# Per-batch Q/K projections with a three-way context load, and a later placement of second-norm work in the FFN loop

A Trainium2 kernel in raw Bass, reviewed for correctness before it was run.

## The reference

~~~python
import numpy as np
import jax
import jax.numpy as jnp
def _softmax(x, axis=-1):
    return jax.nn.softmax(x, axis=axis)
def _gelu(x):
    return jax.nn.gelu(x, approximate=True)
def _silu(x):
    return jax.nn.silu(x)
def _sigmoid(x):
    return jax.nn.sigmoid(x)
def _layernorm(x, axis=-1, eps=1e-05):
    m = jnp.mean(x, axis=axis, keepdims=True)
    v = jnp.var(x, axis=axis, keepdims=True)
    return (x - m) / jnp.sqrt(v + eps)
def _scatter_add(tgt, idx, src, axis=0):
    return tgt.at[idx].add(src)
def _segment_sum(src, seg, n):
    return jax.ops.segment_sum(src, seg, n)
kernel_name = 'mk_flamingo_gated_d1_seqx_r8_7c5b67'
def setup_inputs(seed: int=0):
    np.random.seed(seed)
    _w = jnp.asarray
    def _rec_inputs():
        import jax
        import jax.numpy as jnp
        _rk = jax.random.key(seed)
        x = 7.22e-05 + 1 * jax.random.normal(jax.random.fold_in(_rk, 1), (4, 256, 256), jnp.float32)
        _lenS = 256 - jax.random.randint(jax.random.fold_in(_rk, 7), (4,), 0, max(1, 256 // 4) + 1, jnp.int32)
        _lenS2 = 256 - jax.random.randint(jax.random.fold_in(_rk, 8), (4,), 0, max(1, 256 // 4) + 1, jnp.int32)
        _ctx_1024P = jax.random.normal(jax.random.fold_in(_rk, 11), (4, 16, 128), jnp.float32)
        _ctx_1024c = jax.random.dirichlet(jax.random.fold_in(_rk, 511), 0.3 * jnp.ones((16,), jnp.float32), (4, 256))
        _ctx_1024t = jnp.einsum('bsk,bkd->bsd', _ctx_1024c, _ctx_1024P)
        _ctx_1024t = _ctx_1024t * jax.lax.rsqrt(jnp.mean(jnp.square(_ctx_1024t)) + 1e-12) * 0.953939
        ctx_1024 = 2.81802e-05 + 1.00001 * (_ctx_1024t + 0.3 * jax.random.normal(jax.random.fold_in(_rk, 611), (4, 256, 128), jnp.float32))
        _g = jax.random.normal(jax.random.fold_in(_rk, 9001), (2, 1), jnp.float32)
        _g = jnp.sign(_g) * jnp.maximum(jnp.abs(_g), 1.0) + (_g == 0) * 1.0
        g_xattn = _g[0]
        g_ffn = _g[1]
        return (x, ctx_1024, g_xattn, g_ffn)
    x, ctx_1024, g_xattn, g_ffn = _rec_inputs()
    def _L0_xattn_setup():
        import jax, jax.numpy as jnp
        import numpy as np
        key = jax.random.key(seed)
        ks = jax.random.split(key, 6)
        B, L, N, C, D = (8, 64, 256, 128, 128)
        return {'teacher_logits': jax.random.normal(ks[0], (B, L, N), dtype=jnp.float32), 'teacher_features': jax.random.normal(ks[1], (B, N, C), dtype=jnp.float32), 'Wq': jax.random.normal(ks[2], (D, C), dtype=jnp.float32) * (1.0 / np.sqrt(C)), 'bq': jnp.zeros((D,), dtype=jnp.float32), 'Wk': jax.random.normal(ks[3], (D, C), dtype=jnp.float32) * (1.0 / np.sqrt(C)), 'bk': jnp.zeros((D,), dtype=jnp.float32)}
    _L0_xattn_all = _L0_xattn_setup()
    _L0_xattn_in = {k: v for k, v in _L0_xattn_all.items() if k in ('Wq', 'bq', 'Wk', 'bk')}
    del _L0_xattn_all
    def _L0_ffn_setup():
        import jax, jax.numpy as jnp
        import numpy as np
        BF16 = jnp.bfloat16
        E4M3 = jnp.float8_e4m3fn
        FEATURES = 256
        HIDDEN = 1024
        B, S = (4, 256)
        def _qdot(x, w, out_dtype=BF16):
            return jnp.dot(x.astype(E4M3), w.astype(E4M3), preferred_element_type=out_dtype)
        key = jax.random.key(seed)
        k1, k2, k3 = jax.random.split(key, 3)
        x = jax.random.normal(k1, (B, S, FEATURES), dtype=BF16)
        w_gating = jax.random.normal(k2, (2, FEATURES, HIDDEN), dtype=jnp.float32) / np.sqrt(FEATURES)
        w_linear = jax.random.normal(k3, (HIDDEN, FEATURES), dtype=jnp.float32) / np.sqrt(HIDDEN)
        return {'x': x, 'w_gating': w_gating, 'w_linear': w_linear}
    _L0_ffn_all = _L0_ffn_setup()
    _L0_ffn_in = {k: v for k, v in _L0_ffn_all.items() if k in ('w_gating', 'w_linear')}
    del _L0_ffn_all
    return {'x': x, 'ctx_1024': ctx_1024, 'g_xattn': g_xattn, 'g_ffn': g_ffn, 'L0_xattn_Wq': _L0_xattn_in['Wq'], 'L0_xattn_bq': _L0_xattn_in['bq'], 'L0_xattn_Wk': _L0_xattn_in['Wk'], 'L0_xattn_bk': _L0_xattn_in['bk'], 'L0_ffn_w_gating': _L0_ffn_in['w_gating'], 'L0_ffn_w_linear': _L0_ffn_in['w_linear']}
def reference(x, ctx_1024, g_xattn, g_ffn, L0_xattn_Wq, L0_xattn_bq, L0_xattn_Wk, L0_xattn_bk, L0_ffn_w_gating, L0_ffn_w_linear):
    import jax
    import jax.numpy as jnp
    def _L0_xattn_ref(teacher_logits, teacher_features, Wq, bq, Wk, bk):
        import jax, jax.numpy as jnp
        import numpy as np
        query = jnp.einsum('bnc,dc->bnd', teacher_features, Wq) + bq
        key = jnp.einsum('bnc,dc->bnd', teacher_features, Wk) + bk
        energy = jnp.einsum('bnd,bmd->bnm', query, key)
        attention = jax.nn.softmax(energy, axis=-1)
        x_m = jnp.einsum('bln,bmn->blm', teacher_logits, attention)
        return x_m
    def _L0_ffn_ref(x, w_gating, w_linear):
        import jax, jax.numpy as jnp
        import numpy as np
        BF16 = jnp.bfloat16
        E4M3 = jnp.float8_e4m3fn
        FEATURES = 256
        HIDDEN = 1024
        B, S = (4, 256)
        def _qdot(x, w, out_dtype=BF16):
            return jnp.dot(x.astype(E4M3), w.astype(E4M3), preferred_element_type=out_dtype)
        ff_gate = _qdot(x, w_gating[0])
        gate_value = jax.nn.gelu(ff_gate)
        ff1 = _qdot(x, w_gating[1])
        activations = gate_value * ff1
        outputs = _qdot(activations, w_linear)
        return outputs
    x = x + jnp.tanh(g_xattn[0]) * _L0_xattn_ref(_layernorm(x, axis=-1), ctx_1024, L0_xattn_Wq, L0_xattn_bq, L0_xattn_Wk, L0_xattn_bk)
    x = x + jnp.tanh(g_ffn[0]) * _L0_ffn_ref(_layernorm(x, axis=-1), L0_ffn_w_gating, L0_ffn_w_linear)
    return x
_drawn_inputs = setup_inputs
def setup_inputs(seed=0):
    import zlib
    import numpy as np
    out = dict(_drawn_inputs(seed))
    spreads = {'L0_xattn_bq': (0.0, 0.1), 'L0_xattn_bk': (0.0, 0.1)}
    factors = {}
    for name, (base, spread) in spreads.items():
        noise = np.random.default_rng([zlib.crc32(name.encode()), seed]).standard_normal(out[name].shape)
        drawn = base * np.exp(spread * noise) if base else spread * noise
        out[name] = jnp.asarray(drawn.astype(out[name].dtype))
    for name, factor in factors.items():
        out[name] = (out[name] * factor).astype(out[name].dtype)
    return out
~~~

## The kernel before

This version passed the check below.

~~~python
from contextlib import ExitStack
import concourse.bass as bass
from concourse import mybir
F32 = mybir.dt.float32
F16 = mybir.dt.float16
BF16 = mybir.dt.bfloat16
FP8 = mybir.dt.float8e4
U16 = mybir.dt.uint16
I32 = mybir.dt.int32
ALU = mybir.AluOpType
ACT = mybir.ActivationFunctionType
AX_X = mybir.AxisListType.X
P = 128
ACT_SCALE = 2.0 ** -8
ROUND_TO_E4M3 = 1.5 * 2.0 ** 30
WL_SLOPE = 2.0 ** 20 - 4
WL_OFFSET = 2.0 ** 14
def flamingo_block(nc, params, ctxT, x, xT, w_gating, w_linear, out):
    B, _, LT, D = x.shape
    KC, L = xT.shape[2], xT.shape[3]
    C = ctxT.shape[0]
    NWG, _, _, _, WCOLS = w_gating.shape
    HT = w_linear.shape[1]
    assert L == LT * P and D == KC * P and C == P and 2 * L == 512
    JC = WCOLS // P
    GB = 2
    G = B // GB
    TOK = GB * L
    TT = TOK // P
    LAG = 2
    EPS = 1e-5
    WLC = 1
    WARM_UP = 6
    X_AFTER = (1, 3)
    ctx = ExitStack()
    with ctx:
        def sb(name, shape, dt):
            return ctx.enter_context(nc.sbuf_tensor(name, shape, dt))
        def sem(name):
            return ctx.enter_context(nc.semaphore(name))
        par = sb("par", [P, params.shape[1]], F32)
        wqT, wkT = par[:, 0:P], par[:, P:2 * P]
        bq, bk = par[:, 2 * P:2 * P + 1], par[:, 2 * P + 1:2 * P + 2]
        gates = par[:, 2 * P + 2:2 * P + 4]
        cT = sb("cT", [P, B * L], F32)
        x_sb = sb("x_sb", [P, B, LT, D], F32)
        xT_sb = sb("xT_sb", [P, B, KC, L], F32)
        wg8 = sb("wg8", [P, NWG, KC, 2, WCOLS], FP8)
        wl32 = sb("wl32", [P, HT, D], F32)
        wl_exp = sb("wl_exp", [P, HT, D], F32)
        wl_big = sb("wl_big", [P, HT, D], F32)
        wl_sum = sb("wl_sum", [P, HT, D], F32)
        wl_q = sb("wl_q", [P, HT, D], BF16)
        idle = sb("idle", [P, TOK], BF16)
        table = sb("table", [P, 1], F32)
        ident = sb("ident", [P, P], F32)
        neg_half = sb("neg_half", [P, B, LT], F32)
        tg = sb("tg", [P, 2], F32)
        ntg = sb("ntg", [P, 1], F32)
        yscale = sb("yscale", [P, 1], F32)
        qT = sb("qT", [P, B * L], F32)
        kT = sb("kT", [P, B * L], F32)
        nmax = sb("nmax", [P, B, LT], F32)
        esum = sb("esum", [P, B, LT], F32)
        rsum = sb("rsum", [P, B, LT], F32)
        e = sb("e", [P, B, LT, L], F32)
        attn = sb("attn", [P, B, LT, L], F32)
        attnT = sb("attnT", [P, B, KC, D], F32)
        st1 = sb("st1", [P, B, LT, 6], F32)
        mv1 = sb("mv1", [P, B, LT, 2], F32)
        ve1 = sb("ve1", [P, B, LT], F32)
        r1 = sb("r1", [P, B, LT], F32)
        s1 = sb("s1", [P, B, LT], F32)
        nr1 = sb("nr1", [P, B, LT], F32)
        nms1 = sb("nms1", [P, B, LT], F32)
        xs = sb("xs", [P, B, LT, D], F32)
        x2 = sb("x2", [P, B, LT, D], F32)
        st2 = sb("st2", [P, B, LT, 6], F32)
        mv2 = sb("mv2", [P, B, LT, 2], F32)
        ve2 = sb("ve2", [P, B, LT], F32)
        r2 = sb("r2", [P, B, LT], F32)
        xh = sb("xh", [P, B, LT, D], F32)
        xq = sb("xq", [P, B // GB, KC, TOK], FP8)
        gl = sb("gl", [P, 2, TOK], BF16)
        ap = sb("ap", [P, 2, TOK], F16)
        aq = sb("aq", [P, 4, TOK], F16)
        yo = sb("yo", [P, B, LT, D], F32)
        bank = [ctx.enter_context(nc.psum_tensor(f"bank{i}", [P, 512], F32)) for i in range(8)]
        def halves(t):
            return t[:, :].rearrange("p (a c) -> p a c", a=2)
        proj = bank[0:2]
        enrg = bank[2:6]
        turn_b = [bank[6], bank[1]]
        pv_b = [bank[7], bank[0]]
        gate_b = bank[2:4]
        up_b = bank[4:6]
        y_b = [bank[0:2], bank[6:8]]
        def x2_bank(b):
            return turn_b[1 if b == 1 else 0]
        s_par = sem("s_par")
        s_ctx = [sem(f"s_ctx{h}") for h in range(2)]
        s_x = [sem(f"s_x{b}") for b in range(B)]
        s_xT = [sem(f"s_xT{b}") for b in range(B)]
        s_wg = [sem(f"s_wg{c}") for c in range(NWG)]
        s_wl = [sem(f"s_wl{h}") for h in range(2)]
        ident_zero = sem("ident_zero")
        ident_ready = sem("ident_ready")
        consts_ready = sem("consts_ready")
        gates_ready = sem("gates_ready")
        yscale_ready = sem("yscale_ready")
        idle_ready = sem("idle_ready")
        ntg_ready = sem("ntg_ready")
        q_done = sem("q_done")
        k_done = sem("k_done")
        q_ready = sem("q_ready")
        k_ready = [sem(f"k_ready{h}") for h in range(2)]
        energy_done = sem("energy_done")
        max_ready = sem("max_ready")
        exp_ready = sem("exp_ready")
        rsum_ready = sem("rsum_ready")
        attn_ready = sem("attn_ready")
        pool_attn_ready = sem("pool_attn_ready")
        attn_turned = sem("attn_turned")
        attnT_ready = sem("attnT_ready")
        pv_done = sem("pv_done")
        st1_ready = sem("st1_ready")
        mv1_ready = sem("mv1_ready")
        ve1_ready = sem("ve1_ready")
        r1_ready = sem("r1_ready")
        nr1_ready = sem("nr1_ready")
        s1_ready = sem("s1_ready")
        nms1_ready = sem("nms1_ready")
        xs_ready = sem("xs_ready")
        x2_ready = sem("x2_ready")
        st2_ready = sem("st2_ready")
        mv2_ready = sem("mv2_ready")
        ve2_ready = sem("ve2_ready")
        wl_exp_ready = sem("wl_exp_ready")
        wl_big_ready = sem("wl_big_ready")
        wl_sum_ready = sem("wl_sum_ready")
        wl_q_ready = sem("wl_q_ready")
        r2_ready = sem("r2_ready")
        xh_ready = sem("xh_ready")
        xh_turned = sem("xh_turned")
        xq_ready = sem("xq_ready")
        gate_done = sem("gate_done")
        up_done = sem("up_done")
        gelu_ready = sem("gelu_ready")
        prod_ready = sem("prod_ready")
        aq_ready = sem("aq_ready")
        ffn2_done = sem("ffn2_done")
        y_ready = sem("y_ready")
        s_out = sem("s_out")
        block = ctx.enter_context(nc.Block())
        @block.sync
        def _(sp):
            sp.dma_start(cT[:, 0:TOK], ctxT[:, 0:TOK]).then_inc(s_ctx[0], 16)
            sp.dma_start(cT[:, TOK:2 * TOK], ctxT[:, TOK:2 * TOK]).then_inc(s_ctx[1], 16)
            for b in range(B):
                sp.dma_start(x_sb[:, b], x[b]).then_inc(s_x[b], 16)
            def load_w_linear(h):
                half = slice(h * HT // 2, (h + 1) * HT // 2)
                sp.dma_start(wl32[:, half], w_linear[:, half]).then_inc(s_wl[h], 16)
            load_w_linear(0)
            for b in range(B):
                sp.dma_start(xT_sb[:, b], xT[b]).then_inc(s_xT[b], 16)
            load_w_linear(1)
            for b in range(B):
                sp.wait_ge(y_ready, b + 1)
                sp.dma_start(out[b], yo[:, b]).then_inc(s_out, 16)
            sp.wait_ge(s_out, 16 * B)
        @block.gpsimd
        def _(pool):
            nc.gpsimd.memset(neg_half[:, :, :], -0.5).then_inc(consts_ready, 1)
            nc.gpsimd.memset(ident[:, :], 0.0).then_inc(ident_zero, 1)
            pool.wait_ge(ident_zero, 1)
            nc.gpsimd.affine_select(out=ident[:, :], in_=ident[:, :], compare_op=ALU.not_equal, fill=1.0,
                                    base=0, pattern=[[-1, P]], channel_multiplier=1).then_inc(ident_ready, 1)
            def load_w_gating(c):
                pool.dma_start(wg8[:, c], w_gating[c]).then_inc(s_wg[c], 16)
            def shift_x(b):
                pool.wait_ge(nms1_ready, 1)
                for t in range(LT):
                    nc.gpsimd.tensor_scalar(xs[:, b, t], x_sb[:, b, t], 1.0, nms1[:, b, t:t + 1], ALU.mult,
                                            ALU.add).then_inc(xs_ready, 1)
            def normalise(b):
                pool.wait_ge(exp_ready, LT * (b + 1))
                pool.wait_ge(rsum_ready, b + 1)
                for t in range(LT):
                    nc.gpsimd.tensor_scalar(attn[:, b, t], e[:, b, t], rsum[:, b, t:t + 1], 1.0, ALU.mult,
                                            ALU.mult).then_inc(pool_attn_ready, 1)
            def scales1():
                pool.wait_ge(mv1_ready, LT * B)
                nc.gpsimd.tensor_scalar(ve1[:, :, :], mv1[:, :, :, 1], EPS, None, ALU.add).then_inc(ve1_ready, 1)
                pool.wait_ge(ve1_ready, 1)
                nc.gpsimd.tensor_tensor(r1[:, :, :], ve1[:, :, :], neg_half[:, :, :], ALU.pow).then_inc(r1_ready, 1)
                pool.wait_ge(r1_ready, 1)
                pool.wait_ge(ntg_ready, 1)
                nc.gpsimd.tensor_scalar(nr1[:, :, :], r1[:, :, :], ntg[:, 0:1], None, ALU.mult).then_inc(nr1_ready, 1)
                nc.gpsimd.tensor_scalar(s1[:, :, :], r1[:, :, :], tg[:, 0:1], None, ALU.mult).then_inc(s1_ready, 1)
                pool.wait_ge(nr1_ready, 1)
                nc.gpsimd.tensor_tensor(nms1[:, :, :], nr1[:, :, :], mv1[:, :, :, 0], ALU.mult).then_inc(nms1_ready, 1)
            def scales2(b):
                pool.wait_ge(mv2_ready, LT * (b + 1))
                nc.gpsimd.tensor_scalar(ve2[:, b], mv2[:, b, :, 1], EPS, None, ALU.add).then_inc(ve2_ready, 1)
                pool.wait_ge(ve2_ready, b + 1)
                nc.gpsimd.tensor_tensor(r2[:, b], ve2[:, b], neg_half[:, 0], ALU.pow).then_inc(r2_ready, 1)
            def round_wl(c):
                q = slice(c * WLC, (c + 1) * WLC)
                flat = lambda t: t[:, q].rearrange("p j d -> p (j d)")
                pool.wait_ge(wl_exp_ready, 2 * c * WLC // HT + 1)
                nc.gpsimd.tensor_scalar(flat(wl_big), flat(wl_exp), WL_SLOPE, WL_OFFSET, ALU.mult,
                                        ALU.add).then_inc(wl_big_ready, 1)
                pool.wait_ge(wl_big_ready, c + 1)
                nc.gpsimd.tensor_tensor(flat(wl_sum), flat(wl_big), flat(wl32), ALU.add).then_inc(wl_sum_ready, 1)
                pool.wait_ge(wl_sum_ready, c + 1)
                nc.gpsimd.tensor_tensor(flat(wl_q), flat(wl_sum), flat(wl_big), ALU.subtract).then_inc(wl_q_ready, 1)
            pool.wait_ge(consts_ready, 1)
            pool.wait_ge(s_x[0], 16)
            for c in range(NWG):
                load_w_gating(c)
            scales1()
            shift_x(0)
            round_wl(0)
            normalise(2)
            shift_x(1)
            normalise(3)
            shift_x(2)
            scales2(0)
            shift_x(3)
            scales2(1)
            round_wl(1)
            scales2(2)
            round_wl(2)
            scales2(3)
            for c in range(3, HT // WLC):
                round_wl(c)
        @block.scalar
        def _(act):
            act.dma_start(par[:, :], params).then_inc(s_par, 16)
            act.wait_ge(s_par, 16)
            nc.scalar.activation(tg[:, :], gates, ACT.Tanh).then_inc(gates_ready, 1)
            def q_out(h):
                act.wait_ge(q_done, h + 1)
                nc.scalar.activation(qT[:, h * TOK:(h + 1) * TOK], proj[0][:, :], ACT.Identity,
                                     bias=bq).then_inc(q_ready, 1)
            def k_out():
                act.wait_ge(k_done, 1)
                nc.scalar.activation(kT[:, 0:TOK], proj[1][:, :], ACT.Identity, bias=bk).then_inc(k_ready[0], 1)
            def exps(b):
                act.wait_ge(max_ready, b + 1)
                for t in range(LT):
                    nc.scalar.activation(e[:, b, t], halves(enrg[b])[:, t], ACT.Exp,
                                         bias=nmax[:, b, t:t + 1],
                                         accum_out=esum[:, b, t:t + 1]).then_inc(exp_ready, 1)
            def attn_out(b):
                act.wait_ge(attn_turned, b + 1)
                nc.scalar.copy(attnT[:, b].rearrange("p k d -> p (k d)"), turn_b[b % 2][:, :]).then_inc(attnT_ready, 1)
            def xq_out(b):
                act.wait_ge(xh_turned, b + 1)
                g, o = b // GB, (b % GB) * L
                nc.scalar.activation(xq[:, g, :, o:o + L], halves(x2_bank(b)), ACT.Copy,
                                     saturate=False).then_inc(xq_ready, 1)
            def gelu(n):
                act.wait_ge(gate_done, n + 1)
                if n >= 2:
                    act.wait_ge(prod_ready, n - 1)
                nc.scalar.activation(gl[:, n % 2], gate_b[n % 2][:, :], ACT.Gelu_apprx_tanh).then_inc(gelu_ready, 1)
            q_out(0)
            k_out()
            q_out(1)
            exps(0)
            exps(1)
            attn_out(0)
            exps(2)
            attn_out(1)
            exps(3)
            nc.scalar.activation(table[:, :], tg[:, 0:1], ACT.Gelu_apprx_tanh)
            attn_out(2)
            attn_out(3)
            xq_out(0)
            xq_out(1)
            for n in range(G * HT):
                gelu(n)
                if n == X_AFTER[0]:
                    xq_out(2)
                if n == X_AFTER[1]:
                    xq_out(3)
        @block.vector
        def _(dve):
            def k_out():
                dve.wait_ge(k_done, 2)
                nc.vector.tensor_scalar(kT[:, TOK:2 * TOK], proj[1][:, :], bk, None, ALU.add).then_inc(k_ready[1], 1)
            def stats1(b):
                dve.wait_ge(s_x[b], 16)
                for t in range(LT):
                    nc.vector.bn_stats(st1[:, b, t], x_sb[:, b, t]).then_inc(st1_ready, 1)
                for t in range(LT):
                    dve.wait_ge(st1_ready, LT * b + t + 1)
                    nc.vector.bn_aggr(mv1[:, b, t], st1[:, b, t]).then_inc(mv1_ready, 1)
            def row_max(b):
                dve.wait_ge(energy_done, b + 1)
                nc.vector.tensor_reduce(nmax[:, b], halves(enrg[b]), AX_X, ALU.max,
                                        negate=True).then_inc(max_ready, 1)
            def invert_sum(b):
                dve.wait_ge(exp_ready, LT * (b + 1))
                nc.vector.reciprocal(rsum[:, b], esum[:, b]).then_inc(rsum_ready, 1)
            def normalise(b):
                invert_sum(b)
                dve.wait_ge(rsum_ready, b + 1)
                for t in range(LT):
                    nc.vector.tensor_scalar(attn[:, b, t], e[:, b, t], rsum[:, b, t:t + 1], None,
                                            ALU.mult).then_inc(attn_ready, 1)
            def add_attention(b):
                dve.wait_ge(pv_done, b + 1)
                dve.wait_ge(s1_ready, 1)
                dve.wait_ge(xs_ready, LT * (b + 1))
                for t in range(LT):
                    nc.vector.scalar_tensor_tensor(x2[:, b, t], halves(pv_b[b % 2])[:, t], s1[:, b, t:t + 1], xs[:, b, t],
                                                   ALU.mult, ALU.add).then_inc(x2_ready, 1)
                for t in range(LT):
                    dve.wait_ge(x2_ready, LT * b + t + 1)
                    nc.vector.bn_stats(st2[:, b, t], x2[:, b, t]).then_inc(st2_ready, 1)
                for t in range(LT):
                    dve.wait_ge(st2_ready, LT * b + t + 1)
                    nc.vector.bn_aggr(mv2[:, b, t], st2[:, b, t]).then_inc(mv2_ready, 1)
            def norm2(b):
                dve.wait_ge(r2_ready, b + 1)
                for t in range(LT):
                    nc.vector.tensor_scalar(xh[:, b, t], x2[:, b, t], mv2[:, b, t, 0:1], r2[:, b, t:t + 1],
                                            ALU.subtract, ALU.mult).then_inc(xh_ready, 1)
            def wl_exponents(h):
                dve.wait_ge(s_wl[h], 16)
                half = slice(h * HT // 2, (h + 1) * HT // 2)
                nc.vector.tensor_scalar(wl_exp[:, half].bitcast(I32), wl32[:, half].bitcast(I32), 0x7F800000, None,
                                        ALU.bitwise_and).then_inc(wl_exp_ready, 1)
            def product(n):
                dve.wait_ge(up_done, n + 1)
                dve.wait_ge(gelu_ready, n + 1)
                if n >= 2:
                    dve.wait_ge(aq_ready, n - 1)
                nc.vector.scalar_tensor_tensor(ap[:, n % 2], up_b[n % 2][:, :], ACT_SCALE, gl[:, n % 2],
                                               ALU.mult, ALU.mult).then_inc(prod_ready, 1)
            def round_product(n):
                dve.wait_ge(prod_ready, n + 1)
                if n >= 4:
                    dve.wait_ge(ffn2_done, n - 3)
                nc.vector.tensor_scalar(aq[:, n % 4].bitcast(U16), ap[:, n % 2].bitcast(U16), ROUND_TO_E4M3,
                                        ROUND_TO_E4M3, ALU.add, ALU.subtract).then_inc(aq_ready, 1)
            def finish(g):
                for i in range(GB):
                    b = GB * g + i
                    dve.wait_ge(ffn2_done, HT * (g + 1) + LAG * g * i)
                    nc.vector.scalar_tensor_tensor(yo[:, b].rearrange("p t d -> p (t d)"), y_b[g][i][:, :],
                                                   yscale[:, 0:1], x2[:, b].rearrange("p t d -> p (t d)"),
                                                   ALU.mult, ALU.add).then_inc(y_ready, 1)
            nc.vector.memset(idle[:, :], 0.0).then_inc(idle_ready, 1)
            dve.wait_ge(gates_ready, 1)
            nc.vector.tensor_scalar(ntg[:, :], tg[:, 0:1], -1.0, None, ALU.mult).then_inc(ntg_ready, 1)
            nc.vector.tensor_scalar(yscale[:, :], tg[:, 1:2], 1.0 / ACT_SCALE, None, ALU.mult).then_inc(yscale_ready, 1)
            for b in range(B):
                stats1(b)
            wl_exponents(0)
            row_max(0)
            k_out()
            row_max(1)
            normalise(0)
            row_max(2)
            normalise(1)
            row_max(3)
            invert_sum(2)
            invert_sum(3)
            add_attention(0)
            add_attention(1)
            norm2(0)
            norm2(1)
            wl_exponents(1)
            add_attention(2)
            add_attention(3)
            norm2(2)
            dve.wait_ge(yscale_ready, 1)
            for n in range(G * HT):
                product(n)
                round_product(n)
                if n == 0:
                    norm2(3)
                if n == HT + 2:
                    finish(0)
            finish(1)
        @block.tensor
        def _(pe):
            pe.wait_ge(idle_ready, 1)
            for i in range(WARM_UP):
                nc.tensor.matmul(turn_b[0][:, :], idle[:, 0:P], idle[:, :], start=True, stop=True)
            def project_q(h):
                pe.wait_ge(s_ctx[h], 16)
                pe.wait_ge(s_par, 16)
                if h:
                    pe.wait_ge(q_ready, h)
                nc.tensor.matmul(proj[0][:, :], wqT, cT[:, h * TOK:(h + 1) * TOK], start=True,
                                 stop=True).then_inc(q_done, 1)
            def project_k(h):
                if h:
                    pe.wait_ge(k_ready[0], 1)
                nc.tensor.matmul(proj[1][:, :], wkT, cT[:, h * TOK:(h + 1) * TOK], start=True,
                                 stop=True).then_inc(k_done, 1)
            def energy(b):
                pe.wait_ge(q_ready, b // GB + 1)
                pe.wait_ge(k_ready[b // GB], 1)
                for t in range(LT):
                    m = b * L + t * P
                    mm = nc.tensor.matmul(halves(enrg[b])[:, t], qT[:, m:m + P], kT[:, b * L:(b + 1) * L],
                                          start=True, stop=True)
                mm.then_inc(energy_done, 1)
            def turn(to, src):
                for k in range(KC):
                    for t in range(LT):
                        mm = nc.tensor.transpose(halves(to)[:, k, t * P:(t + 1) * P],
                                                 src[:, t, k * P:(k + 1) * P], ident[:, :])
                return mm
            def turn_attention(b):
                if b == 0:
                    pe.wait_ge(ident_ready, 1)
                if b < 2:
                    pe.wait_ge(attn_ready, LT * (b + 1))
                else:
                    pe.wait_ge(pool_attn_ready, LT * (b - 1))
                    pe.wait_ge(attnT_ready, b - 1)
                if b == 1:
                    pe.wait_ge(k_ready[1], 1)
                turn(turn_b[b % 2], attn[:, b]).then_inc(attn_turned, 1)
            def attend(b):
                pe.wait_ge(attnT_ready, b + 1)
                pe.wait_ge(s_xT[b], 16)
                if b == 1:
                    pe.wait_ge(q_ready, 2)
                if b >= 2:
                    pe.wait_ge(x2_ready, LT * (b - 1))
                for t in range(LT):
                    for k in range(KC):
                        mm = nc.tensor.matmul(halves(pv_b[b % 2])[:, t], xT_sb[:, b, k, t * P:(t + 1) * P],
                                              attnT[:, b, k], start=(k == 0), stop=(k == KC - 1))
                mm.then_inc(pv_done, 1)
            def turn_x2(b):
                pe.wait_ge(xh_ready, LT * (b + 1))
                pe.wait_ge(attnT_ready, B)
                if b >= 2:
                    pe.wait_ge(xq_ready, b if b == 3 else 1)
                turn(x2_bank(b), xh[:, b]).then_inc(xh_turned, 1)
            def ffn1(n):
                g, j = divmod(n, HT)
                if j == 0:
                    pe.wait_ge(xq_ready, GB * (g + 1))
                if n == 0:
                    pe.wait_ge(exp_ready, LT * B)
                if g == 0 and j % JC == 0:
                    pe.wait_ge(s_wg[j // JC], 16)
                c, o = j // JC, (j % JC) * P
                if n >= 2:
                    pe.wait_ge(gelu_ready, n - 1)
                for k in range(KC):
                    mm = nc.tensor.matmul(gate_b[n % 2][:, :], wg8[:, c, k, 0, o:o + P], xq[:, g, k],
                                          start=(k == 0), stop=(k == KC - 1))
                mm.then_inc(gate_done, 1)
                if n >= 2:
                    pe.wait_ge(prod_ready, n - 1)
                for k in range(KC):
                    mm = nc.tensor.matmul(up_b[n % 2][:, :], wg8[:, c, k, 1, o:o + P], xq[:, g, k],
                                          start=(k == 0), stop=(k == KC - 1))
                mm.then_inc(up_done, 1)
            def ffn2(n, banks=range(GB)):
                g, j = divmod(n, HT)
                pe.wait_ge(aq_ready, n + 1)
                if g == 0 and j % WLC == 0:
                    pe.wait_ge(wl_q_ready, j // WLC + 1)
                if n == 0:
                    pe.wait_ge(x2_ready, LT * B)
                    pe.wait_ge(xq_ready, 2)
                if n == HT:
                    pe.wait_ge(xq_ready, B)
                for i, t in ((i, t) for i in banks for t in range(LT)):
                    mm = nc.tensor.matmul(halves(y_b[g][i])[:, t], aq[:, n % 4, (i * LT + t) * P:(i * LT + t + 1) * P],
                                          wl_q[:, j], start=(j == 0 and t == 0), stop=(j == HT - 1),
                                          skip_group_check=True)
                mm.then_inc(ffn2_done, 1)
            project_q(0)
            project_k(0)
            project_q(1)
            energy(0)
            project_k(1)
            energy(1)
            energy(2)
            turn_attention(0)
            energy(3)
            turn_attention(1)
            attend(0)
            attend(1)
            turn_attention(2)
            turn_attention(3)
            attend(2)
            turn_x2(0)
            turn_x2(1)
            attend(3)
            for n in range(G * HT):
                ffn1(n)
                if n >= LAG:
                    ffn2(n - LAG)
                if n == X_AFTER[0]:
                    turn_x2(2)
                if n == X_AFTER[1]:
                    turn_x2(3)
            for i in range(GB):
                for n in range(G * HT - LAG, G * HT):
                    ffn2(n, [i])
def kernel(x, ctx_1024, g_xattn, g_ffn, L0_xattn_Wq, L0_xattn_bq, L0_xattn_Wk, L0_xattn_bk,
           L0_ffn_w_gating, L0_ffn_w_linear):
    import numpy as np
    import concourse.bacc as bacc
    from concourse.bass_utils import run_bass_kernel_spmd
    x, ctx_1024, g_xattn, g_ffn, wq, bq, wk, bk, wg, wl = (
        np.asarray(a) for a in (x, ctx_1024, g_xattn, g_ffn, L0_xattn_Wq, L0_xattn_bq, L0_xattn_Wk, L0_xattn_bk,
                                L0_ffn_w_gating, L0_ffn_w_linear))
    B, L, D = x.shape
    C = ctx_1024.shape[2]
    H = wg.shape[2]
    NWG = 4
    cols = [wq.T, wk.T, bq[:, None], bk[:, None], np.broadcast_to(g_xattn[None, :], (P, 1)),
            np.broadcast_to(g_ffn[None, :], (P, 1))]
    arrays = {
        "params": np.concatenate(cols, axis=1),
        "ctxT": ctx_1024.transpose(2, 0, 1).reshape(C, B * L),
        "x": x.reshape(B, L // P, P, D).transpose(0, 2, 1, 3),
        "xT": x.transpose(0, 2, 1).reshape(B, D // P, P, L).transpose(0, 2, 1, 3),
        "w_gating": wg.reshape(2, D // P, P, NWG, H // NWG).transpose(3, 2, 1, 0, 4),
        "w_linear": wl.reshape(H // P, P, D).transpose(1, 0, 2),
    }
    arrays = {k: np.ascontiguousarray(v) for k, v in arrays.items()}
    nc = bacc.Bacc("TRN2", target_bir_lowering=False, num_devices=1)
    args = [nc.dram_tensor(k, v.shape, mybir.dt.from_np(v.dtype), kind="ExternalInput").ap()
            for k, v in arrays.items()]
    out = nc.dram_tensor("out", (B, P, L // P, D), F32, kind="ExternalOutput").ap()
    flamingo_block(nc, *args, out)
    r = run_bass_kernel_spmd(nc, [arrays], core_ids=[0])
    y = r.results[0]["out"]
    return y.transpose(0, 2, 1, 3).reshape(B, L, D)
~~~

## The change

The change shortens the start of the kernel. The context arrives in three DMAs and Q and K are projected one batch at a time, so the first energy matmul needs only batch 0. The two halves of each projection bank act as a two-deep buffer, and ScalarE takes over every K evacuation from VectorE. Later, `wl_exponents(1)` and `norm2(2)` move into the first FFN trips, so the FFN can begin sooner, and `norm2(3)` moves from trip 0 to trip 3, with `X_AFTER` moved to (4, 5).

~~~diff
--- before.py
+++ after.py
@@ -30,9 +30,10 @@
     LAG = 2
     EPS = 1e-5
     WLC = 1
     WARM_UP = 6
-    X_AFTER = (1, 3)
+    CTX_CUTS = ((0, 1), (1, 2), (2, 4))
+    X_AFTER = (4, 5)
     ctx = ExitStack()
     with ctx:
         def sb(name, shape, dt):
             return ctx.enter_context(nc.sbuf_tensor(name, shape, dt))
@@ -97,9 +98,9 @@
         y_b = [bank[0:2], bank[6:8]]
         def x2_bank(b):
             return turn_b[1 if b == 1 else 0]
         s_par = sem("s_par")
-        s_ctx = [sem(f"s_ctx{h}") for h in range(2)]
+        s_ctx = [sem(f"s_ctx{c}") for c in range(len(CTX_CUTS))]
         s_x = [sem(f"s_x{b}") for b in range(B)]
         s_xT = [sem(f"s_xT{b}") for b in range(B)]
         s_wg = [sem(f"s_wg{c}") for c in range(NWG)]
         s_wl = [sem(f"s_wl{h}") for h in range(2)]
@@ -112,9 +113,9 @@
         ntg_ready = sem("ntg_ready")
         q_done = sem("q_done")
         k_done = sem("k_done")
         q_ready = sem("q_ready")
-        k_ready = [sem(f"k_ready{h}") for h in range(2)]
+        k_ready = sem("k_ready")
         energy_done = sem("energy_done")
         max_ready = sem("max_ready")
         exp_ready = sem("exp_ready")
         rsum_ready = sem("rsum_ready")
@@ -153,10 +154,10 @@
         s_out = sem("s_out")
         block = ctx.enter_context(nc.Block())
         @block.sync
         def _(sp):
-            sp.dma_start(cT[:, 0:TOK], ctxT[:, 0:TOK]).then_inc(s_ctx[0], 16)
-            sp.dma_start(cT[:, TOK:2 * TOK], ctxT[:, TOK:2 * TOK]).then_inc(s_ctx[1], 16)
+            for c, (b0, b1) in enumerate(CTX_CUTS):
+                sp.dma_start(cT[:, b0 * L:b1 * L], ctxT[:, b0 * L:b1 * L]).then_inc(s_ctx[c], 16)
             for b in range(B):
                 sp.dma_start(x_sb[:, b], x[b]).then_inc(s_x[b], 16)
             def load_w_linear(h):
                 half = slice(h * HT // 2, (h + 1) * HT // 2)
@@ -226,10 +227,10 @@
             shift_x(1)
             normalise(3)
             shift_x(2)
             scales2(0)
+            scales2(1)
             shift_x(3)
-            scales2(1)
             round_wl(1)
             scales2(2)
             round_wl(2)
             scales2(3)
@@ -239,15 +240,16 @@
         def _(act):
             act.dma_start(par[:, :], params).then_inc(s_par, 16)
             act.wait_ge(s_par, 16)
             nc.scalar.activation(tg[:, :], gates, ACT.Tanh).then_inc(gates_ready, 1)
-            def q_out(h):
-                act.wait_ge(q_done, h + 1)
-                nc.scalar.activation(qT[:, h * TOK:(h + 1) * TOK], proj[0][:, :], ACT.Identity,
+            def q_out(b):
+                act.wait_ge(q_done, b + 1)
+                nc.scalar.activation(qT[:, b * L:(b + 1) * L], halves(proj[0])[:, b % 2], ACT.Identity,
                                      bias=bq).then_inc(q_ready, 1)
-            def k_out():
-                act.wait_ge(k_done, 1)
-                nc.scalar.activation(kT[:, 0:TOK], proj[1][:, :], ACT.Identity, bias=bk).then_inc(k_ready[0], 1)
+            def k_out(b):
+                act.wait_ge(k_done, b + 1)
+                nc.scalar.activation(kT[:, b * L:(b + 1) * L], halves(proj[1])[:, b % 2], ACT.Identity,
+                                     bias=bk).then_inc(k_ready, 1)
             def exps(b):
                 act.wait_ge(max_ready, b + 1)
                 for t in range(LT):
                     nc.scalar.activation(e[:, b, t], halves(enrg[b])[:, t], ACT.Exp,
@@ -266,12 +268,17 @@
                 if n >= 2:
                     act.wait_ge(prod_ready, n - 1)
                 nc.scalar.activation(gl[:, n % 2], gate_b[n % 2][:, :], ACT.Gelu_apprx_tanh).then_inc(gelu_ready, 1)
             q_out(0)
-            k_out()
+            k_out(0)
             q_out(1)
+            k_out(1)
+            q_out(2)
             exps(0)
+            k_out(2)
+            q_out(3)
             exps(1)
+            k_out(3)
             attn_out(0)
             exps(2)
             attn_out(1)
             exps(3)
@@ -287,11 +294,8 @@
                 if n == X_AFTER[1]:
                     xq_out(3)
         @block.vector
         def _(dve):
-            def k_out():
-                dve.wait_ge(k_done, 2)
-                nc.vector.tensor_scalar(kT[:, TOK:2 * TOK], proj[1][:, :], bk, None, ALU.add).then_inc(k_ready[1], 1)
             def stats1(b):
                 dve.wait_ge(s_x[b], 16)
                 for t in range(LT):
                     nc.vector.bn_stats(st1[:, b, t], x_sb[:, b, t]).then_inc(st1_ready, 1)
@@ -361,9 +365,8 @@
             for b in range(B):
                 stats1(b)
             wl_exponents(0)
             row_max(0)
-            k_out()
             row_max(1)
             normalise(0)
             row_max(2)
             normalise(1)
@@ -373,17 +376,19 @@
             add_attention(0)
             add_attention(1)
             norm2(0)
             norm2(1)
-            wl_exponents(1)
             add_attention(2)
             add_attention(3)
-            norm2(2)
             dve.wait_ge(yscale_ready, 1)
             for n in range(G * HT):
                 product(n)
                 round_product(n)
-                if n == 0:
+                if n == 1:
+                    wl_exponents(1)
+                if n == 2:
+                    norm2(2)
+                if n == 3:
                     norm2(3)
                 if n == HT + 2:
                     finish(0)
             finish(1)
@@ -391,23 +396,23 @@
         def _(pe):
             pe.wait_ge(idle_ready, 1)
             for i in range(WARM_UP):
                 nc.tensor.matmul(turn_b[0][:, :], idle[:, 0:P], idle[:, :], start=True, stop=True)
-            def project_q(h):
-                pe.wait_ge(s_ctx[h], 16)
+            def project_q(b):
+                pe.wait_ge(s_ctx[min(b, len(CTX_CUTS) - 1)], 16)
                 pe.wait_ge(s_par, 16)
-                if h:
-                    pe.wait_ge(q_ready, h)
-                nc.tensor.matmul(proj[0][:, :], wqT, cT[:, h * TOK:(h + 1) * TOK], start=True,
+                if b >= 2:
+                    pe.wait_ge(q_ready, b - 1)
+                nc.tensor.matmul(halves(proj[0])[:, b % 2], wqT, cT[:, b * L:(b + 1) * L], start=True,
                                  stop=True).then_inc(q_done, 1)
-            def project_k(h):
-                if h:
-                    pe.wait_ge(k_ready[0], 1)
-                nc.tensor.matmul(proj[1][:, :], wkT, cT[:, h * TOK:(h + 1) * TOK], start=True,
+            def project_k(b):
+                if b >= 2:
+                    pe.wait_ge(k_ready, b - 1)
+                nc.tensor.matmul(halves(proj[1])[:, b % 2], wkT, cT[:, b * L:(b + 1) * L], start=True,
                                  stop=True).then_inc(k_done, 1)
             def energy(b):
-                pe.wait_ge(q_ready, b // GB + 1)
-                pe.wait_ge(k_ready[b // GB], 1)
+                pe.wait_ge(q_ready, b + 1)
+                pe.wait_ge(k_ready, b + 1)
                 for t in range(LT):
                     m = b * L + t * P
                     mm = nc.tensor.matmul(halves(enrg[b])[:, t], qT[:, m:m + P], kT[:, b * L:(b + 1) * L],
                                           start=True, stop=True)
@@ -426,15 +431,15 @@
                 else:
                     pe.wait_ge(pool_attn_ready, LT * (b - 1))
                     pe.wait_ge(attnT_ready, b - 1)
                 if b == 1:
-                    pe.wait_ge(k_ready[1], 1)
+                    pe.wait_ge(k_ready, B)
                 turn(turn_b[b % 2], attn[:, b]).then_inc(attn_turned, 1)
             def attend(b):
                 pe.wait_ge(attnT_ready, b + 1)
                 pe.wait_ge(s_xT[b], 16)
                 if b == 1:
-                    pe.wait_ge(q_ready, 2)
+                    pe.wait_ge(q_ready, B)
                 if b >= 2:
                     pe.wait_ge(x2_ready, LT * (b - 1))
                 for t in range(LT):
                     for k in range(KC):
@@ -485,18 +490,22 @@
                 mm.then_inc(ffn2_done, 1)
             project_q(0)
             project_k(0)
             project_q(1)
+            project_k(1)
             energy(0)
-            project_k(1)
+            project_q(2)
             energy(1)
+            project_k(2)
+            project_q(3)
             energy(2)
+            project_k(3)
             turn_attention(0)
             energy(3)
             turn_attention(1)
             attend(0)
+            turn_attention(2)
             attend(1)
-            turn_attention(2)
             turn_attention(3)
             attend(2)
             turn_x2(0)
             turn_x2(1)
~~~

## The check

The check is the build for the chip, then a run in the instruction-level simulator with its race detector on. The run must end, and the outputs must be finite and agree with the reference within bounds. The ways it can end:

A. it passes
B. a data race: two accesses to the same memory (SBUF, PSUM or DRAM) that nothing orders, a PSUM bank conflict among them
C. a semaphore race: a wait that different increments can meet, or an increment or clear that is not ordered with a wait and can change what the wait sees
D. deadlock or hang: instructions wait on each other for ever, whether the build finds the cycle, the simulator stops, or the run times out
E. NaN or inf turns up in an output or on the way
F. wrong values: finite, but they differ from the reference by more than the check allows
G. a read of memory that was never written or still holds another tile's data, or an access out of bounds
H. the build refuses the kernel: no space, an operand or instruction that the hardware rules do not allow, or a check of the builder such as low-precision accumulation
I. the chip stops the program with an error

## The review, before the run

Sizes: B=4, L=256, LT=KC=2, TOK=512, HT=8, JC=2, G=GB=2, LAG=2.

**Projection banks (highest risk).** `proj[0]` is bank 0 and `proj[1]` is bank 1; each is 512 fp32, one whole bank. `project_q(b)` writes `halves(proj[0])[:, b % 2]`, and `q_out(b)` reads the same half on ScalarE.
- Same half: q(2) waits `q_ready >= 1` and q(3) waits `q_ready >= 2`, which covers reuse by address. K does the same with `k_ready`.
- Other half of the same bank: q(1) waits only for `s_ctx[1]` and `s_par`. PE issues q(0), k(0), q(1), while ScalarE starts `q_out(0)` once `q_done` is 1. Nothing orders PE's write of bank 0 columns 256–511 against ScalarE's read of columns 0–255.
- The pattern repeats. k(1) is unordered with `k_out(0)`; q(2) with `q_out(1)`, since `q_ready >= 1` proves only `q_out(0)`; q(3) with `q_out(2)`; and K likewise.

All 128 partitions are involved, so every quadrant is shared. The Trainium skill's PSUM page says that two engines on one bank and quadrant collide even on disjoint columns, and that guarding must be by bank rather than by address.

The old code waited for `q_ready` or `k_ready[0]` before any rewrite of the bank. Every other bank in this kernel still hands over whole: `energy_done`, `attn_turned` and `pv_done` fire only after the last matmul into the bank, and the final `ffn2(n, [i])` splits by bank. No older place proves that half-bank overlap is tolerated.

**Written-bits.** q(1) with `start=True` clears the bits of the whole bank, not its data. Each projection is a single start/stop matmul, so values survive. `energy` already does the same with two halves.

**Later users of banks 0 and 1.** `attend(1)` waits `q_ready >= 4` before bank 0. `turn_attention(1)` waits `k_ready >= 4` before bank 1. Both are safe.

**Context.** `cT` batches 0, 1 and 2–3 map to `s_ctx[0..2]` through `min(b, 2)`. Each `project_k(b)` follows `project_q(b)` on PE. `qT` and `kT` are guarded by `q_ready`/`k_ready >= b + 1`, both incremented in order by ScalarE alone.

**Deadlock, opening.**
- `exps(0)` needs energy(0), which needs only `q_out(0)` and `k_out(0)`.
- `k_out(2)` needs k(2), after energy(1), which needs `q_out(1)` and `k_out(1)`; both come earlier.
- `k_out(3)` needs k(3), after energy(2), which needs `q_out(2)` and `k_out(2)`.
- energy(3) needs `k_out(3)`, which precedes `attn_out(0)`.
- `turn_attention(2)` before `attend(1)` needs Pool's `normalise(2)`, which rests on `exps(2)` and `invert_sum(2)`, never on `attend(1)`.

**Pool reorder.** `scales2(1)` needs `mv2_ready >= 4`, hence `xs_ready >= 4`; shifts 0–2 are already done. `shift_x(3)` follows, and only `add_attention(3)` needs it.

**FFN loop.**
- `norm2(2)` after trip 2 and `norm2(3)` after trip 3 precede `turn_x2(2)` and `turn_x2(3)` at trips 4 and 5.
- PE at trip 4 needs `prod_ready >= 3` and `aq_ready >= 3`, available before `turn_x2(2)` and `turn_x2(3)`.
- `turn_x2(3)` waits `xq_ready >= 3`, supplied by `xq_out(2)` after gelu(4).
- ffn1(8) needs `xq_ready >= 4`, supplied after gelu(5).
- `round_wl(4)` waits `wl_exp_ready >= 2`, given after trip 1; ffn2(4) needs `wl_q_ready >= 5` only at trip 6.
- `scales2(2)` and `scales2(3)` sit before `round_wl(4)`, so there is no cycle.
- Bank 6 reuse is covered by `xq_ready` 1, then 3, then 4 at ffn2(8).

**Numerics and build.** ScalarE `Identity` with `bias=bk` computes the same sum as the removed VectorE add. The 256-column views match forms already used for `enrg`. SBUF size and semaphore count are unchanged.

**Least trusted place:** `project_q(1)` beside `q_out(0)` in bank 0, and its K twin in bank 1. A pass requires the detector to compare PSUM accesses by byte range only.

A 0.29, B 0.64, C 0.01, D 0.02, E 0.01, F 0.01, G 0.01, H 0.01, I 0.00

Forecast: B

## The result

The version failed with a data race.

~~~text
PsumBankConflict: PSUM bank conflict (core 0): Activation READ(bank0) and the earlier PE WRITE(bank0) both use PSUM bank 0, partitions 0-31, and nothing orders them: the earlier instruction is PE instruction #9 and engine Activation is only synchronized with PE instructions through #7. Two engines may not access one 2048-byte PSUM bank within the same 32-partition quadrant at the same time, reads included and whether or not their bytes overlap (here partitions 0-127 on PE and 0-127 on Activation): the bank is one single-ported RAM per partition and the hardware does not arbitrate. On trn2 the NEFF runs to completion and NRT reports TRAINIUM_NC_ERROR_TYPE_PSUM_COLLISION (NRT_EXEC_COMPLETED_WITH_ERR, code 1004), a colliding read can return corrupted data and a colliding Activation or DVE write is mostly dropped; measured for every pairing of a PE write, an Activation read or write and a DVE read or write in one block, clean across quadrants and across banks. Order the two with a semaphore wait, or put them on different banks. (neuron-cc's scheduler fences such pairs, in a pass concourse does not run; Tile serializes the accesses to each PSUM bank.)
Prior Instruction I-532 :  PE Matmult wait:S[s_par]>=16 out=[dt.float32@bank0_set+256:[[512, 128], [1, 256]]] in=[dt.float32@cT_set+256:[[1024, 128], [1, 256]], dt.float32@par_set:[[260, 128], [1, 128]]] start_tensor_calc=True stop_tensor_calc=True tile_size=(128, 128) tile_position=(0, 0)  update:S[q_done]++1
Current Instruction I-188 : ACT Activation wait:S[q_done]>=1 out=[dt.float32@qT_set:[[1024, 128], [1, 256]]] in=[dt.float32@bank0_set:[[512, 128], [1, 256]], dt.float32@par_set+256:[[260, 128], [1, 1]], 1, 0] func=ActivationFunctionType.Identity  update:S[q_ready]++1
~~~

## The repair

A later version passed the same check. Against the failing version:

~~~diff
--- before.py
+++ after.py
@@ -89,7 +89,8 @@
         bank = [ctx.enter_context(nc.psum_tensor(f"bank{i}", [P, 512], F32)) for i in range(8)]
         def halves(t):
             return t[:, :].rearrange("p (a c) -> p a c", a=2)
-        proj = bank[0:2]
+        q_b = [bank[0], bank[1]]
+        k_b = [bank[7], bank[5]]
         enrg = bank[2:6]
         turn_b = [bank[6], bank[1]]
         pv_b = [bank[7], bank[0]]
@@ -243,11 +244,11 @@
             nc.scalar.activation(tg[:, :], gates, ACT.Tanh).then_inc(gates_ready, 1)
             def q_out(b):
                 act.wait_ge(q_done, b + 1)
-                nc.scalar.activation(qT[:, b * L:(b + 1) * L], halves(proj[0])[:, b % 2], ACT.Identity,
+                nc.scalar.activation(qT[:, b * L:(b + 1) * L], q_b[b % 2][:, 0:L], ACT.Identity,
                                      bias=bq).then_inc(q_ready, 1)
             def k_out(b):
                 act.wait_ge(k_done, b + 1)
-                nc.scalar.activation(kT[:, b * L:(b + 1) * L], halves(proj[1])[:, b % 2], ACT.Identity,
+                nc.scalar.activation(kT[:, b * L:(b + 1) * L], k_b[b % 2][:, 0:L], ACT.Identity,
                                      bias=bk).then_inc(k_ready, 1)
             def exps(b):
                 act.wait_ge(max_ready, b + 1)
@@ -402,12 +403,12 @@
                 pe.wait_ge(s_par, 16)
                 if b >= 2:
                     pe.wait_ge(q_ready, b - 1)
-                nc.tensor.matmul(halves(proj[0])[:, b % 2], wqT, cT[:, b * L:(b + 1) * L], start=True,
+                nc.tensor.matmul(q_b[b % 2][:, 0:L], wqT, cT[:, b * L:(b + 1) * L], start=True,
                                  stop=True).then_inc(q_done, 1)
             def project_k(b):
                 if b >= 2:
                     pe.wait_ge(k_ready, b - 1)
-                nc.tensor.matmul(halves(proj[1])[:, b % 2], wkT, cT[:, b * L:(b + 1) * L], start=True,
+                nc.tensor.matmul(k_b[b % 2][:, 0:L], wkT, cT[:, b * L:(b + 1) * L], start=True,
                                  stop=True).then_inc(k_done, 1)
             def energy(b):
                 pe.wait_ge(q_ready, b + 1)
@@ -432,13 +433,13 @@
                     pe.wait_ge(pool_attn_ready, LT * (b - 1))
                     pe.wait_ge(attnT_ready, b - 1)
                 if b == 1:
-                    pe.wait_ge(k_ready, B)
+                    pe.wait_ge(q_ready, B)
                 turn(turn_b[b % 2], attn[:, b]).then_inc(attn_turned, 1)
             def attend(b):
                 pe.wait_ge(attnT_ready, b + 1)
                 pe.wait_ge(s_xT[b], 16)
-                if b == 1:
-                    pe.wait_ge(q_ready, B)
+                if b < 2:
+                    pe.wait_ge(q_ready if b else k_ready, 3)
                 if b >= 2:
                     pe.wait_ge(x2_ready, LT * (b - 1))
                 for t in range(LT):
~~~

## Which parts matter

Each of these was run through the same check:

- only the part of the repair at lines 435 to 441 (from `pe.wait_ge(k_ready, B)`) of the failing version: failed with a data race, as before
- the repair without its part at lines 435 to 441 (from `pe.wait_ge(k_ready, B)`) of the failing version: passed the check

## Why

The fault is the use of the two halves of one PSUM bank as a two-deep buffer between TensorE and ScalarE. `proj[0]` is `bank[0]`, with 512 fp32 columns filling one 2048-byte bank. `project_q(b)` writes `halves(proj[0])[:, b % 2]` and `q_out(b)` reads the same expression. The only reuse guard in `project_q` is `if b >= 2:` with `pe.wait_ge(q_ready, b - 1)`. It protects the same half two batches later and says nothing about the other half.

The order of events follows from the code. TensorE issues six warm-up matmuls, then `project_q(0)`, `project_k(0)` and `project_q(1)`. Counted one per matmul from 1, these three are PE instructions #7, #8 and #9. `q_out(0)` waits for `q_done >= 1`, which `project_q(0)` supplies, so ScalarE is synchronised through #7.

`project_q(1)` waits only for its context chunk and `s_par`. It may therefore write columns 256–511 of bank 0 while `q_out(0)` reads columns 0–255. The message shows this pair: the PE output is `bank0_set+256` from `cT_set+256`, and the Activation reads `bank0_set` into the start of `qT_set` under `wait:S[q_done]>=1`. The bytes are disjoint, but the rule covers a whole bank within a 32-partition quadrant, and both accesses span all 128 partitions.

The version before had no such pair. It filled a whole bank with each projection, and `project_q(1)` waited for `q_ready` before rewriting it.

The working part of the repair is `q_b = [bank[0], bank[1]]`, `k_b = [bank[7], bank[5]]` and the four lines that now use them. Batches of opposite parity sit in different banks, so the old `b >= 2` waits now guard whole banks: `project_q(2)` returns to bank 0 after `q_ready >= 1`, that is, after `q_out(0)`. This is a cure, because the two engines no longer share a bank without an order, and the overlap of projection and evacuation remains.

The edited waits in `turn_attention` and `attend` have nothing to do with the fault. Alone they failed as before, and the repair without them passed. The code explains this. `energy(3)` precedes `turn_attention(1)`, `attend(0)` and `attend(1)` on TensorE and already waits for `q_ready >= 4` and `k_ready >= 4`. Every projection read is finished before banks 1, 7 and 0 are taken again. Bank 5 is `enrg[3]`, first written for energies by `energy(3)` itself, after the same waits.

The other parts of the change (the three context chunks, the Pool reorder, `X_AFTER`, the late `norm2` and `wl_exponents`) stay in the repaired version and pass, so they are not enough to cause this failure.

Two things stay open. The message names only bank 0. By reading, `project_k(1)` against `k_out(0)` in bank 1 has the same gap, but no run moved the Q banks without the K banks. Making TensorE wait for `q_ready` and `k_ready` to reach `b` for every `b >= 1` would also order the pairs at the cost of some of that overlap (not run).

## On a chip

It would also do harm on a chip whenever the two accesses overlap in time, which depends on how soon the second context chunk lands. The Trainium skill's PSUM page records that a TensorE write against a ScalarE read in one bank and quadrant, disjoint columns included, raises `PSUM_COLLISION`, ends with status 1004 and mostly gives the reader wrong data. That this kernel collides on a chip was not run.

## The review in hindsight

The review forecast B and named the exact pair in the message. The deciding step was to take each half as part of one bank and to list what `project_q(1)` actually waits for: "Nothing orders PE's write of bank 0 columns 256–511 against ScalarE's read of columns 0–255." It then applied the bank-and-quadrant rule in place of byte ranges.

It also checked that no older place in the kernel showed half-bank overlap to be tolerated, since `energy_done`, `attn_turned` and `pv_done` fire after the last matmul into a bank. The later users of banks 0 and 1, which it cleared, indeed needed no change: the repair passed with those waits left as they were. The K twin it listed, `project_k(1)` against `k_out(0)`, is supported by the code, but no message shows it. Its "and K likewise" for the later batches is too broad: `project_k(2)` and `project_k(3)` follow `energy(1)` and `energy(2)` on TensorE, whose waits for `k_ready` 2 and 3 already put them behind `k_out(1)` and `k_out(2)`.

## What to carry to other kernels

When one PSUM bank is split into halves for double buffering between two engines, check the order of accesses by bank and quadrant, not by column. A wait that guards reuse of the same half, such as `b >= 2` waiting for `b - 1`, does not by itself order the neighbouring half. Give each buffer its own bank, then check for every borrowed bank that its next user already sits behind the last read. Here an earlier wait on the same engine's queue was enough.
